# A change to a kernel

A Trainium2 kernel in raw Bass. Each change is traced through the code before it is run; then its result is given, and at the end why.

## The kernel

This version passes the check below. Parts that the changes do not touch are left out, as marked.

~~~python
import math
from contextlib import ExitStack, contextmanager
import numpy as np
import concourse.bass as bass
from concourse import mybir
P = 128
F32 = mybir.dt.float32
BF16 = mybir.dt.bfloat16
F16 = mybir.dt.float16
I32 = mybir.dt.int32
U32 = mybir.dt.uint32
ALU = mybir.AluOpType
# ... lines 13 to 19 left out
HEAD = 16
PAIR_SWAP = [i ^ 1 for i in range(32)]
class Chain:
    def __init__(self, eng, sem, base=0):
        self.eng, self.sem, self.base, self.n = eng, sem, base, 0
    def step(self, ins):
        ins.then_inc(self.sem, 1)
        self.n += 1
    def wait(self):
        self.eng.wait_ge(self.sem, self.base + self.n)
@contextmanager
def signals(nc, prefix):
    held = []
    def sem(name):
        held.append(nc.alloc_semaphore(f"{prefix}{name}"))
        return held[-1]
    yield sem
    with nc.Block() as block:
        @block.gpsimd
        def _(pool):
            pool.dma_reset()
            numbers = sorted(one.num for one in held)
            starts = [n for n in numbers if n - 1 not in numbers]
            for first in starts:
                last = first
                while last + 1 in numbers:
                    last += 1
                pool.sem_clear(range(first, last + 1))
    for one in held:
        nc.release_semaphore(one)
def flamingo_gated_stack(nc, x, fside_sq, ctx, fside_pos, g_xattn, g_ffn, gate_w, gate_b, W1, W2, W3,
                         Ws1, Ws2, Ws3, Wq, Wkv, Wout, bout, router_w, w1, w2, w3, out, upto=9):
    NB, S, D = x.shape
    TB = S // P
    NT = NB * TB
    DC = D // P
    I0 = ctx.shape[2]
    with ExitStack() as top:
        X = top.enter_context(nc.sbuf_tensor("X", [P, NT, D], F32))
        identf = top.enter_context(nc.sbuf_tensor("identf", [P, P], F32))
        identb = top.enter_context(nc.sbuf_tensor("identb", [P, P], BF16))
        tg = top.enter_context(nc.sbuf_tensor("tg", [P, 4], F32))
        ln_eps = top.enter_context(nc.sbuf_tensor("ln_eps", [P, 1], F32))
        PS = top.enter_context(nc.psum_tensor("PS", [P, 8, 512], F32))
        tables = nc.dram_tensor("rope_tables", (NB, P, 2, S), F32).ap()
        k_raw = nc.dram_tensor("k_raw", (NB * DC, P, S), F32).ap()
        k_parts = nc.dram_tensor("k_parts", (NB, 3, D, S), BF16).ap()
        v_dram = nc.dram_tensor("v_units", (NB, DC, P, TB, (P // HEAD) * 2 * HEAD), F32).ap()
        l0_xattn(nc, X, PS, identf, identb, tg, ln_eps, x, fside_sq, ctx, g_xattn, g_ffn, fside_pos, Wkv, tables, k_raw, v_dram)
# ... lines 69 to 77 stand in the diff
             tables_dram, k_raw, v_dram):
    NB, S, D = x.shape
    TB, DC = S // P, D // P
    I0 = ctx.shape[2]
    IC = I0 // P
    with ExitStack() as s:
        def sb(name, shape, dt=F32):
            return s.enter_context(nc.sbuf_tensor(name, shape, dt))
        sem = s.enter_context(signals(nc, "l0_"))
        class Linear:
            def __init__(self, n, k, xin, win, banks):
# ... lines 89 to 139 left out
        side = SideJobs(nc, sb, sem, PS, identf, ctx, fside_pos, Wkv, tables_dram, k_raw, v_dram)
# ... lines 141 to 149 left out
        steps = sem("vector_steps")
# ... lines 151 to 160 left out
        block = s.enter_context(nc.Block())
        @block.sync
        def _(sp):
            sp.dma_start(X[:, 0:TB, :], x_v[:, 0:TB, :]).then_inc(x_loaded[0], 16)
            sp.dma_start(guw[:], fside_v[0]).then_inc(up.w_loaded, 16)
            sp.dma_start(dw[:], ctx_v[0]).then_inc(down.w_loaded, 16)
            sp.dma_start(gates[:, 0:2], g_xattn.partition_broadcast(P)).then_inc(gates_loaded, 16)
            sp.dma_start(gates[:, 2:4], g_ffn.partition_broadcast(P)).then_inc(gates_loaded, 16)
            side.sync_start(sp)
            sp.dma_start(X[:, TB:, :], x_v[:, TB:, :]).then_inc(x_loaded[1], 16)
            with sp.Fori(1, NB) as b:
                sp.wait_ge(up.scales_ready, b)
                sp.dma_start(guw[:], fside_v[bass.ds(b, 1)].rearrange("a p t d -> p (a t) d")).then_inc(up.w_loaded, 16)
                side.sync_load(sp, b)
                sp.wait_ge(down.scales_ready, b)
                sp.dma_start(dw[:], ctx_v[bass.ds(b, 1)].rearrange("a p t d -> p (a t) d")).then_inc(down.w_loaded, 16)
                side.sync_store(sp, b - 1)
            side.sync_store(sp, NB - 1)
            side.sync_end(sp)
        @block.gpsimd
        def _(pool):
            pool.memset(identf[:], 0.0).then_inc(consts_ready, 1)
            pool.memset(identb[:], 0.0).then_inc(consts_ready, 1)
            pool.memset(ln_eps[:], LN_EPS).then_inc(consts_ready, 1)
            pool.wait_ge(consts_ready, 3)
            for m in (identf, identb):
                pool.affine_select(out=m[:], in_=m[:], compare_op=ALU.not_equal, fill=1.0, base=0,
                                   pattern=[[-1, P]], channel_multiplier=1).then_inc(consts_ready, 1)
            side.pool(pool)
# ... lines 190 to 235 left out
        def _(pe):
            pe.wait_ge(consts_ready, 5)
            side.tensor_start(pe)
            def batch(b, first, last):
                pe_linear(pe, b, up, (0, 1, 2, 3), first)
                pe_linear(pe, b, down, (4, 5, 6, 7), first)
                side.tensor_end(pe, b)
            batches(pe, batch)
# ... lines 244 to 260 left out
        def _(act):
            act.wait_ge(gates_loaded, 32)
            nc.scalar.activation(tg[:], gates[:], ACT.Tanh).then_inc(tg_ready, 1)
            act.wait_ge(consts_ready, 5)
            side.scalar_start(act)
            def root(b):
                act.wait_ge(var_ready, b + 1)
                nc.scalar.activation(sd[:], mv[:, :, 1], ACT.Sqrt, bias=ln_eps[:]).then_inc(sd_ready, 1)
            def batch(b, first, last):
                act_linear(act, b, up, (0, 1, 2), first)
                side.scalar(act, b, 3, first)
                for t in range(TB):
                    act.wait_ge(hs_ready, b * TB + t + 1)
                    nc.scalar.activation(silu_g[:, t, :], hs[:, t, 0:I0], ACT.Silu).then_inc(silu_ready, 1)
                act_linear(act, b, down, (4, 5, 6), first)
                if not last:
                    root(b + 1)
                side.scalar(act, b, 7, first)
            root(0)
            batches(act, batch)
        def vector_scales(v, b, L, ch, meanwhile=(None, None)):
# ... lines 282 to 287 left out
            ch.wait()
            ch.step(nc.vector.tensor_scalar(L.amax[:], L.amax[:], QUANT_EPS, None, ALU.max))
            ch.wait()
            ch.step(nc.vector.reciprocal(L.inv_w[:], L.amax[:, L.kc:]))
            ch.wait()
            nc.vector.tensor_tensor(L.ratio[:], L.amax[:, 0:L.kc], L.inv_w[:], ALU.mult).then_inc(L.ratio_ready, 1)
            v.wait_ge(L.root_ready, b + 1)
            ch.step(nc.vector.tensor_scalar(L.s_col[:], L.root[:], QUANT_EPS, None, ALU.max))
            ch.wait()
# ... lines 297 to 300 left out
            ch.wait()
            ch.step(nc.vector.tensor_reduce(L.row_max[:, 0:4], L.xs[:], AX.X, ALU.max, apply_absolute_value=True))
            ch.step(nc.vector.tensor_reduce(L.row_max[:, 4:8], L.ws[:], AX.X, ALU.max, apply_absolute_value=True))
            ch.wait()
            ch.step(nc.vector.tensor_scalar(L.scale[:], L.row_max[:], QUANT_EPS, 1.0 / QMAX, ALU.max, ALU.mult))
            ch.wait()
# ... lines 307 to 310 left out
            ch.wait()
# ... lines 312 to 323 left out
        def _(v):
            v.wait_ge(x_loaded[0], 16)
            STATS, SCALES, Y = TB + 1, 14, TB - 1
            def rows(b, t):
                return X[:, bass.ds(b * TB + t, 1), :].rearrange("p a d -> p (a d)")
            def norm_steps(b):
# ... lines 330 to 333 left out
                def normalize():
                    ch.wait()
# ... lines 336 to 341 left out
                    ch.wait()
# ... lines 343 to 347 left out
            def batch(b, first, last):
# ... lines 349 to 352 left out
                for t in range(TB):
                    v.wait_ge(up.product_done, b * TB + t + 1)
                    nc.vector.scalar_tensor_tensor(hs[:, t, :], PS[:, t, :], up.scale[:, t:t + 1], up.wsc_row[:],
                                                   ALU.mult, ALU.mult).then_inc(hs_ready, 1)
# ... lines 357 to 370 left out
                nc.vector.scalar_tensor_tensor(xb.rearrange("p t d -> p (t d)"), y[:].rearrange("p t d -> p (t d)"),
                                               tg[:, 0:1], xb.rearrange("p t d -> p (t d)"), ALU.mult, ALU.add).then_inc(x_updated, 1)
# ... lines 373 to 379 left out
class Moe:
    def __init__(self, name, tokens, experts, inner, dt):
        self.name, self.E, self.I, self.dt = name, experts, inner, dt
        self.IC = inner // P
        self.NT = tokens // P
        self.tiles = -(-(2 * self.NT + experts - 1) // (2 * UNROLL)) * 2 * UNROLL
UNROLL = 4
class Weights:
    FILLS, RING = 6, 4
    def __init__(self, nc, sb, sem, PS, identf, W13, W2, W1_d, W2_d, W3_d, Ws1, Ws2, Ws3):
        self.nc, self.PS, self.identf, self.W13, self.W2 = nc, PS, identf, W13, W2
        self.E, self.I, self.D = W1_d.shape
        self.IC, self.DC = self.I // P, self.D // P
        assert self.DC + self.IC == self.FILLS and 2 * self.I == 512
        self.raw13 = sb("raw13", [P, 2 * self.IC, self.D])
        self.raw2 = sb("raw2", [P, self.DC, self.I])
        self.loaded13, self.loaded2 = sem("loaded13"), sem("loaded2")
        self.filled, self.taken = sem("filled"), sem("fill_taken")
        rows = "(t p) d -> p t d"
        self.sources = [(Ws1.rearrange(rows, p=P), Ws3.rearrange(rows, p=P), Ws2.rearrange(rows, p=P))]
        self.sources += [(W1_d[e].rearrange(rows, p=P), W3_d[e].rearrange(rows, p=P), W2_d[e].rearrange(rows, p=P))
                         for e in range(self.E)]
# ... lines 402 to 420 left out
        for m, block in enumerate(blocks):
# ... lines 422 to 425 left out
        which = (n - 1) % (self.E + 1)
# ... lines 427 to 429 left out
def moe_front(nc, X, PS, identf, ln_eps, moe, router_w, before, ones_b, gate_b, softmax_first, weights, pos,
              tile_set, token_of, xn_dram, shared=None, load_weights=None):
    NB, TB = moe.NT // 4, 4
    D = X.shape[2]
    DC, E, I, IC = D // P, moe.E, moe.I, moe.IC
    with ExitStack() as s:
        def sb(name, shape, dt=F32):
            return s.enter_context(nc.sbuf_tensor(f"{moe.name}r_{name}", shape, dt))
        sem = s.enter_context(signals(nc, f"{moe.name}_"))
# ... lines 439 to 450 left out
        gate_b_row = sb("gate_b", [P, E])
# ... lines 452 to 466 left out
        steps = sem("norm_steps")
        xn_v = xn_dram.rearrange("(b t p) d -> b p t d", p=P, t=TB)
        router = Router(nc, sb, sem, PS[:, 4, :], moe, before, ones_b, logits, gate_b_row, softmax_first, weights, pos,
                        tile_set, token_of, xh[:].rearrange("p t d -> p (t d)").bitcast(F16))
        if shared:
            W13, W2, tgate, raw = shared
            turned = Weights(nc, sb, sem, PS, identf, W13, W2, *raw)
# ... lines 474 to 506 left out
        block = s.enter_context(nc.Block())
        @block.sync
        def _(sp):
            sp.dma_start(rw[:], router_w).then_inc(rw_loaded, 16)
            if gate_b is not None:
                sp.dma_start(gate_b_row[:], gate_b.partition_broadcast(P)).then_inc(gb_loaded, 16)
                sp.wait_ge(gb_loaded, 16)
            if shared:
                turned.sync(sp)
            else:
                for b in range(NB):
                    store(sp, b)
                sp.wait_ge(xn_stored, 16 * NB)
        @block.vector
        def _(v):
            ch = Chain(v, steps)
            def norm(b):
                for t in range(TB):
                    ch.step(nc.vector.bn_stats(stats[:, t, :], X[:, b * TB + t, :]))
                ch.wait()
# ... lines 527 to 531 left out
                ch.wait()
# ... lines 533 to 566 left out
        def _(act):
# ... lines 568 to 572 left out
            def root(b):
                act.wait_ge(var_ready, b + 1)
                nc.scalar.activation(sd[:], mv[:, :, 1], ACT.Sqrt, bias=ln_eps[:]).then_inc(sd_ready, 1)
# ... lines 576 to 593 left out
            def take_z(j):
# ... lines 595 to 597 left out
                nc.scalar.activation(Z[j % TB][:], PS[:, 7, :], ACT.Copy, scale=tgate).then_inc(z_ready, 1)
            def tile(j):
# ... lines 600 to 603 left out
                nc.scalar.copy(UP[j % 2][:], PS[:, 5, I:2 * I]).then_inc(silu_ready, 1)
# ... lines 605 to 609 left out
                nc.scalar.copy(HT[j % 2][:].rearrange("p c n -> p (c n)"), PS[:, 6, 0:I]).then_inc(HT_ready, 1)
# ... lines 611 to 613 left out
        def _(pool):
            router.pool_start(pool)
            if shared:
                store(pool, 0)
            def gate(j):
                pool.wait_ge(silu_ready, j + 1)
                if j >= 2:
                    pool.wait_ge(h_turned, j - 1)
                nc.gpsimd.tensor_tensor(H[j % 2][:], SG[j % 2][:], UP[j % 2][:], ALU.mult).then_inc(gated, 1)
            if load_weights:
                load_weights(pool)
            if shared:
                for b in range(NB):
                    if b < LAST:
                        store(pool, b + 1)
                    for t in range(TB):
                        gate(b * TB + t)
                pool.wait_ge(xn_stored, 16 * NB)
        @block.tensor
        def _(pe):
# ... lines 634 to 688 left out
class Router:
    def __init__(self, nc, sb, sem, bank, moe, before, ones_b, logits, gate_b_row, softmax_first, weights, pos,
                 tile_set, token_of, onehot):
        self.nc, self.bank, self.moe, self.before, self.ones_b, self.logits = nc, bank, moe, before, ones_b, logits
        self.gate_b_row, self.softmax_first, self.weights, self.pos = gate_b_row, softmax_first, weights, pos
        self.tile_set, self.token_of = tile_set, token_of
        E, NT, R = moe.E, moe.NT, moe.tiles
        by_tile = self.by_tile = [P, NT, E]
        self.top = sb("top", [P, 2, NT])
# ... lines 698 to 734 left out
        self.steps = sem("route_steps")
# ... lines 736 to 740 left out
    def pool_start(self, pool):
        moe = self.moe
# ... lines 743 to 745 left out
        pool.iota(self.tile_iota[:], pattern=[[1, moe.tiles]], base=0, channel_multiplier=0, **exact).then_inc(self.iotas_ready, 1)
# ... lines 747 to 757 left out
    def scalar_place(self, act):
        act.wait_ge(self.placed, 1)
        self.nc.scalar.copy(self.token_of[:], self.bank[:, 0:self.moe.tiles]).then_inc(self.token_of_ready, 1)
# ... lines 761 to 768 left out
    def tensor(self, pe):
# ... lines 770 to 773 left out
        self.nc.tensor.matmul(self.bank[:, n:2 * n], self.ones_b[:], m, start=True, stop=True).then_inc(self.ranks_done, 1)
    def vector(self, v):
        nc, E, NT, R = self.nc, self.moe.E, self.moe.NT, self.moe.tiles
        ch = Chain(v, self.steps)
        def do(ins):
            ch.step(ins)
            ch.wait()
# ... lines 781 to 788 left out
        if self.softmax_first:
            do(nc.vector.tensor_reduce(self.top[:, 0, :], self.logits[:], AX.X, ALU.max))
            nc.vector.tensor_tensor(self.rank[:], self.logits[:], over_e(self.top[:, 0, :]), ALU.subtract).then_inc(self.shifted, 1)
# ... lines 792 to 810 left out
        else:
            v.wait_ge(self.mask_ready, 1)
            nc.vector.tensor_tensor(self.first[:], self.top[:, 1, :], self.top[:, 0, :], ALU.subtract).then_inc(self.shifted, 1)
# ... lines 814 to 842 left out
        ch.wait()
# ... lines 844 to 848 left out
        ch.wait()
        nc.vector.tensor_copy(self.pos[:], self.posf[:]).then_inc(self.slots_ready, 1)
# ... lines 851 to 856 left out
class KeyRotation:
    LAG = 1
    STEPS = 7
    def __init__(self, nc, sb, sem, k_raw, tables_dram, k_parts):
        self.nc, self.k_raw, self.tables_dram, self.k_parts = nc, k_raw, tables_dram, k_parts
        self.NB, _, _, self.S = tables_dram.shape
        self.units = k_raw.shape[0]
        self.DC = self.units // self.NB
        self.tab = sb("rotation", [P, self.NB, 2, self.S])
        self.raw = [sb(f"k_raw{k}", [P, 1, self.S]) for k in range(2)]
        self.swapped = sb("k_swapped", [P, 1, self.S])
        self.parts = [sb(f"k_parts{k}", [P, 3, self.S], BF16) for k in range(2)]
        self.tab_loaded = sem("rotation_loaded")
        self.raw_loaded = [sem(f"k_raw_loaded{k}") for k in range(2)]
        self.cut = sem("k_cut")
        self.parts_stored = [sem(f"k_parts_stored{k}") for k in range(2)]
        self.steps = sem("k_steps")
    def at(self, group, turn, lag):
        half = turn // 2 - lag
        batch, chunk = group + half // self.DC, half % self.DC
        number = batch * self.DC + chunk
        if isinstance(number, int) and not 0 <= number < self.units:
            return None
        return number, batch, chunk
    def sync_start(self, sp):
        sp.dma_start(self.tab[:], self.tables_dram.rearrange("b p k s -> p b k s")).then_inc(self.tab_loaded, 16)
    def sync(self, sp, group, turn):
# ... lines 884 to 886 left out
        if unit:
# ... lines 888 to 890 left out
            sp.dma_start(self.raw[k][:, 0, :], self.k_raw[bass.ds(m, 1)].rearrange("a p s -> p (a s)")).then_inc(self.raw_loaded[k], 16)
# ... lines 892 to 900 left out
    def vector(self, v, group, turn):
# ... lines 902 to 907 left out
        ch = Chain(v, self.steps, m * self.STEPS)
        if turn % 2 == 0:
# ... lines 910 to 914 left out
            ch.wait()
            ch.step(nv.tensor_tensor(raw, raw, self.tab[:, bass.ds(b, 1), 0, :], ALU.mult))
            ch.step(nv.tensor_tensor(swapped, swapped, self.tab[:, bass.ds(b, 1), 1, :], ALU.mult))
            ch.wait()
            ch.step(nv.tensor_tensor(raw, raw, swapped, ALU.add))
        else:
            ch.n = 4
            ch.wait()
# ... lines 923 to 925 left out
            ch.wait()
            ch.step(nv.tensor_tensor(raw, raw, parts[:, 0:1, :], ALU.subtract))
            ch.wait()
            ch.step(nv.tensor_copy(parts[:, 1:2, :], raw))
            ch.wait()
            nv.tensor_tensor(parts[:, 2:3, :], raw, parts[:, 1:2, :], ALU.subtract).then_inc(self.cut, 1)
def expert_tiles(nc, PS, ident, moe, W13, W2, tile_set, token_of, xn_dram, y_dram, keys=None):
    I, IC, T, dt = moe.I, moe.IC, moe.tiles, moe.dt
    D = xn_dram.shape[1]
# ... lines 935 to 938 left out
    with ExitStack() as s:
        def sb(name, shape, dt=F32):
            return s.enter_context(nc.sbuf_tensor(f"{moe.name}_{name}", shape, dt))
        sem = s.enter_context(signals(nc, f"{moe.name}_"))
# ... lines 943 to 966 left out
        block = s.enter_context(nc.Block())
# ... lines 968 to 996 left out
        def _(pool):
            def gather(j, k):
                if not (isinstance(j, int) and j < U):
                    pool.wait_ge(x_turned, j - U + 1)
                    pool.wait_ge(gathered[k], nth(j, k, 16) - 16)
                pool.tensor_copy(idx[:, k:k + 1], token_of[:, bass.ds(j, 1)]).then_inc(idx_ready, 1)
                pool.wait_ge(idx_ready, j + 1)
                pool.nop(nofuse=True)
                pool.indirect_dma_start(out=G[k][:], out_offset=None, in_=xn_dram,
                                        in_offset=bass.IndirectOffsetOnAxis(ap=idx[:, k:k + 1].bitcast(U32), axis=0)).then_inc(gathered[k], 16)
            pipelined(pool, [(gather, 0)])
        @block.tensor
        def _(pe):
# ... lines 1010 to 1054 left out
        def _(act):
            def copy_x(j, k):
                act.wait_ge(x_turned, j + 1)
                if not (isinstance(j, int) and j < U):
                    act.wait_ge(up_done, j - U + 1)
                src = PS[:, k % 2, 0:D // 2].bitcast(dt) if narrow else PS[:, k % 2, :]
                nc.scalar.copy(GT[k][:].rearrange("p c n -> p (c n)"), src).then_inc(GT_ready, 1)
            def silu(j, k):
                if narrow:
                    act.wait_ge(h13_ready, j + 1)
                    src = H13[k][:, 0:I]
                else:
                    act.wait_ge(up_done, j + 1)
                    src = PS[:, 2 + k % 2, 0:I]
                if not (isinstance(j, int) and j < U):
                    act.wait_ge(h_ready, j - U + 1)
                nc.scalar.activation(SG[k][:], src, ACT.Silu).then_inc(silu_ready, 1)
            def copy_y(j, k):
                act.wait_ge(y_done, j + 1)
                if not (isinstance(j, int) and j < U):
                    act.wait_ge(y_stored[k], nth(j, k, 16) - 16)
                nc.scalar.copy(Y[k][:], PS[:, 6 + k % 2, :]).then_inc(y_ready, 1)
            pipelined(act, [(copy_x, 0), (silu, 1), (copy_y, th + 1)])
        @block.vector
        def _(v):
            def round_h(j, k):
                v.wait_ge(up_done, j + 1)
                if not (isinstance(j, int) and j < U):
                    v.wait_ge(h_ready, j - U + 1)
                nc.vector.tensor_copy(H13[k][:], PS[:, 2 + k % 2, 0:2 * I]).then_inc(h13_ready, 1)
            def gate(j, k):
                v.wait_ge(silu_ready, j + 1)
                if not (isinstance(j, int) and j < U):
                    v.wait_ge(h_turned, j - U + 1)
                if narrow:
                    v.wait_ge(h13_ready, j + 1)
                up_half = H13[k][:, I:] if narrow else PS[:, 2 + k % 2, I:2 * I]
                nc.vector.tensor_tensor(H[k][:], SG[k][:], up_half, ALU.mult).then_inc(h_ready, 1)
            def copy_h(j, k):
                v.wait_ge(h_turned, j + 1)
                if not (isinstance(j, int) and j < U):
                    v.wait_ge(y_done, j - U + 2)
                src = PS[:, 4 + k % 2, 0:I // 2].bitcast(dt) if narrow else PS[:, 4 + k % 2, 0:I]
                nc.vector.tensor_copy(HT[k][:].rearrange("p c n -> p (c n)"), src).then_inc(HT_ready, 1)
            pipelined(v, ([(round_h, 1)] if narrow else []) + [(gate, 1), (copy_h, th)],
                      (lambda group, i: key_work.vector(v, group, i)) if keys else None)
        @block.sync
        def _(sp):
            def store(j, k):
                sp.wait_ge(y_ready, j + 1)
                sp.dma_start(y_v[bass.ds(j, 1)].rearrange("a p d -> p (a d)"), Y[k][:]).then_inc(y_stored[k], 16)
            if keys:
                key_work.sync_start(sp)
            pipelined(sp, [(store, th + 1)], (lambda group, i: key_work.sync(sp, group, i)) if keys else None)
            if keys:
# ... lines 1110 to 1162 stand in the diff
        @block.gpsimd
        def _(pool):
            pool.memset(before[:], 1.0).then_inc(ready, 1)
            pool.memset(ones_b[:], 1.0).then_inc(ready, 1)
            pool.wait_ge(ready, 2)
# ... lines 1168 to 1193 stand in the diff
                [("v", 0), ("v", 1)], [], [("v", 2)], [("v", 3)])
    JOBS = [job for slot in SCHEDULE for job in slot]
    WAVES = 17
    def __init__(self, nc, sb, sem, PS, identf, ctx, fside_pos, Wkv, tables_dram, k_raw, v_dram):
        self.nc, self.bank, self.identf = nc, PS[:, self.BANK, :], identf
        self.fside_pos, self.Wkv, self.tables_dram, self.k_raw, self.v_dram = fside_pos, Wkv, tables_dram, k_raw, v_dram
        self.NB, self.S, C = ctx.shape
        self.NPOS = fside_pos.shape[2]
        self.CC, self.TB, self.D = C // P, self.S // P, Wkv.shape[1] // 2
        self.DC, self.NH = self.D // P, self.D // HEAD
        S = self.S
# ... lines 1205 to 1208 left out
        self.pos = sb("pos", [1, S, self.NPOS])
# ... lines 1210 to 1238 left out
    def sync_start(self, sp):
        sp.dma_start(self.wkv[:], self.Wkv.rearrange("(c p) n -> p c n", p=P)).then_inc(self.wkv_loaded, 16)
        sp.dma_start(self.cin[:], self.ctx_v[0]).then_inc(self.ctx_loaded, 16)
        sp.dma_start(self.pos[:], self.fside_pos[0:1]).then_inc(self.ctx_loaded, 16)
    def sync_load(self, sp, b):
        sp.wait_ge(self.made, self.count(b - 1, "r", 0))
        sp.dma_start(self.cin[:], self.ctx_v[bass.ds(b, 1)].rearrange("a p t c -> p (a t) c")).then_inc(self.ctx_loaded, 16)
        sp.dma_start(self.pos[:], self.fside_pos[bass.ds(b, 1)]).then_inc(self.ctx_loaded, 16)
    def sync_store(self, sp, b):
        for c in range(self.DC):
            sp.wait_ge(self.taken, self.count(b, "k", c))
            sp.dma_start(self.k_raw[bass.ds(b * self.DC + c, 1)].rearrange("a p s -> p (a s)"), self.kf[:, c, :]).then_inc(self.k_stored, 16)
# ... lines 1251 to 1315 left out
    def pool(self, pool):
# ... lines 1317 to 1332 left out
        def batch(b, first):
            ch = Chain(pool, self.steps_wave, b * self.WAVES)
            def do(ins):
                ch.step(ins)
                ch.wait()
# ... lines 1338 to 1342 left out
            for k, quarter in ((0, 0.25), (1, 0.0)):
                rest = self.rest[:, k, :]
                do(g.tensor_scalar(self.turns[:], self.ang[:], 1 / (2 * math.pi), quarter, ALU.mult, ALU.add))
                do(g.tensor_scalar(self.turns[:], self.turns[:], ROUNDER, ROUNDER, ALU.add, ALU.subtract))
                src = self.ang[:]
                for c in (TWO_PI_HI, TWO_PI_MID, TWO_PI_LO):
                    do(g.tensor_scalar(self.whole[:], self.turns[:], -c, 0.0, ALU.mult, ALU.add))
# ... lines 1350 to 1358 left out
            g.tensor_scalar(self.tab[:, 1, :], self.tab[:, 1, :], self.cols[:, 1:2], None, ALU.mult).then_inc(self.tab_ready, 1)
            pool.wait_ge(self.tab_ready, b + 1)
            pool.nop(nofuse=True)
            pool.dma_start(self.tables_dram[bass.ds(b, 1)].rearrange("a p k s -> p (a k) s"), self.tab[:]).then_inc(self.tab_stored, 16)
# ... lines 1363 to 1366 left out
def rotate_and_cut(eng, ch, src, swapped, turned, tab, n, parts, ready):
    cos = tab[:, 0, :].unsqueeze(1).to_broadcast([P, n, 512])
    sin = tab[:, 1, :].unsqueeze(1).to_broadcast([P, n, 512])
    ch.step(eng.tensor_tensor(turned, src, cos, ALU.mult))
    ch.step(eng.tensor_tensor(swapped, swapped, sin, ALU.mult))
    ch.wait()
    ch.step(eng.tensor_tensor(turned, turned, swapped, ALU.add))
    ch.wait()
    ch.step(eng.tensor_scalar(parts[0], turned, 1.0, 0.0, ALU.mult, ALU.add))
    ch.wait()
    ch.step(eng.tensor_tensor(turned, turned, parts[0], ALU.subtract))
    ch.wait()
# ... lines 1379 to 1385 stand in the diff
    Q_PART = (0, 0, 1, 1, 0, 2)
    K_PART = (0, 1, 0, 1, 2, 0)
    SLOTS = len(Q_PART)
    KR = SLOTS * HEAD
    RING = 4
    NU = NB * DC
    assert DC == RING
    q_parts = nc.dram_tensor("a_q_parts", (NU, 3, P, S), BF16).ap()
    m_rows = nc.dram_tensor("a_m_rows", (NU, 3 * HU, S), BF16).ap()
    with ExitStack() as s:
        def sb(name, shape, dt=F32):
            return s.enter_context(nc.sbuf_tensor(f"a_{name}", shape, dt))
        sem = s.enter_context(signals(nc, "a_"))
# ... lines 1399 to 1405 left out
        E = [sb(f"E{k}", [P, 4, S]) for k in range(2)]
# ... lines 1407 to 1414 left out
        parts = sb("parts", [P, 3, S], BF16)
        top = sb("top", [P, HU, TB])
        ntop = sb("ntop", [P, TB, HU])
        mcut = sb("mcut", [P, TB, 3, HU], BF16)
        mT = sb("mT", [3 * HU, S], BF16)
        OT = sb("OT", [P, S])
# ... lines 1421 to 1426 stand in the diff
        tab_loaded = sem("tab_loaded")
        kv_loaded = [sem(f"kv_loaded{k}") for k in range(RING)]
        q_stored = sem("q_stored")
        m_stored = sem("m_stored")
        m_loaded = sem("m_loaded")
        job_done = sem("job_done")
# ... lines 1433 to 1456 left out
        def is_unit(b, c):
            return not isinstance(b, int) or 0 <= 4 * b + c < NU
        def is_batch(b):
            return not isinstance(b, int) or 0 <= b < NB
        def before(b, c, n):
# ... lines 1462 to 1467 left out
        def jobs(b, c, slot):
# ... lines 1469 to 1478 left out
            add(4, "o", before(b, c, 1), 1)
            add(8, "a", before(b, c, 1))
            add(10, "m", before(b, c, -1))
# ... lines 1482 to 1506 left out
        def max_heads(b, c):
            return [(before(b, c, -1), 4 + st) if st < 4 else (before(b, c, -2), st - 4) for st in range(8)]
        def n_max(unit, h, pair):
            b, c = unit
            return b * (DC * HU * 2) + c * HU * 2 + h * 2 + pair + 1
        def n_st(unit, step, h):
# ... lines 1513 to 1518 stand in the diff
        def _(sp):
            sp.dma_start(wq[:], Wq.rearrange("(c p) n -> p c n", p=P)).then_inc(w_loaded, 16)
            sp.dma_start(wo[:], Wout.rearrange("(c p) n -> p c n", p=P)).then_inc(w_loaded, 16)
            sp.dma_start(tbias[:], bout.partition_broadcast(P)).then_inc(w_loaded, 16)
            def turn(b, c):
                unit = before(b, c, -3)
# ... lines 1525 to 1527 left out
                if unit[1] == 0:
                    if not is_first(unit):
                        sp.wait_ge(parts_ready, n_unit(unit) - 1)
                    sp.dma_start(tab[0][:], tables_dram[bass.ds(unit[0], 1)].rearrange("a p k s -> p (a k) s")).then_inc(tab_loaded, 16)
                if not is_first(unit, RING):
                    sp.wait_ge(pv_done, n_unit(unit, 8) - RING * 8)
                for i, part in enumerate(K_PART):
                    sp.dma_start(K6[k][i * HEAD:(i + 1) * HEAD], k_parts[bass.ds(unit[0], 1), part, k * P:(k + 1) * P, :]
                                 .rearrange("a (h d) s -> d (a h) s", d=HEAD)).then_inc(kv_loaded[k], 16)
                sp.dma_start(V[k][:].rearrange("p t h d -> p (t h d)"), v_dram[bass.ds(unit[0], 1), k].rearrange("a p t n -> p (a t n)")).then_inc(kv_loaded[k], 16)
                sp.wait_ge(parts_ready, n_unit(unit))
                u_q = q_parts[bass.ds(unit[0] * DC + k, 1)]
                sp.dma_start(u_q.rearrange("a i p s -> p (a i) s"), parts[:]).then_inc(q_stored, 16)
                sp.wait_ge(q_stored, n_unit(unit, 16))
                for i, part in enumerate(Q_PART):
                    sp.dma_start(Q6[k][i * HEAD:(i + 1) * HEAD], q_parts[bass.ds(unit[0] * DC + k, 1), part]
                                 .rearrange("a (h d) s -> d (a h) s", d=HEAD)).then_inc(q_loaded[k], 16)
            turns(sp, turn)
        @block.gpsimd
# ... lines 1547 to 1554 stand in the diff
                    pool.wait_ge(tab_loaded, (q[0] + 1) * 16)
                    if not is_first(q):
                        pool.wait_ge(q_stored, n_unit(q, 16) - 16)
                    rotate_and_cut(nc.gpsimd, Chain(pool, steps_rotate, (n_unit(q) - 1) * ROTATE), qf[:], swapped[:], qf[:],
                                   tab[0], 1, [parts[:, i:i + 1, :] for i in range(3)], parts_ready)
                unit = before(b, c, -1)
# ... lines 1561 to 1563 left out
                row = m_rows[bass.ds(unit[0] * DC + unit[1], 1)]
# ... lines 1565 to 1572 left out
        @block.tensor
        def _(pe):
# ... lines 1575 to 1577 left out
            def do(kind, unit, extra):
                b, c = unit
                if kind == "x":
                    pe.wait_ge(xh_ready, b + 1)
                    for t in range(TB):
                        last = nc.tensor.transpose(B[:, t * P:(t + 1) * P], xh[:, t, extra * P:(extra + 1) * P], identf[:])
# ... lines 1584 to 1675 left out
        def _(act):
            act.wait_ge(w_loaded, 48)
            def turn(b, c):
# ... lines 1679 to 1715 left out
                for step in range(8):
                    if c == 0 and step == 3 and is_batch(b + 1):
                        act.wait_ge(var_ready, b + 2)
                        nc.scalar.activation(sd[:], mv[:, :, 1], ACT.Sqrt, bias=ln_eps[:]).then_inc(sd_ready, 1)
# ... lines 1720 to 1722 left out
                    if step == 0:
                        take_sum(before(b, c, 1), 1)
                    if step == 4:
                        take_sum((b, c), 0)
                    slot(2 * step + 1)
            turns(act, turn)
        @block.vector
        def _(v):
# ... lines 1731 to 1746 stand in the diff
                        at(t, stat)
                    def aggregate():
                        chn.wait()
                        v.nop(nofuse=True)
                        for t in range(TB):
                            last = nc.vector.bn_aggr(mv[:, t, :], stats[:, t, :])
                        last.then_inc(var_ready, 1)
                    def normalize():
                        v.wait_ge(sd_ready, nb + 1)
                        chn.step(nc.vector.reciprocal(rstd[:], sd[:]))
                        chn.wait()
                        if not (isinstance(nb, int) and nb == 0):
                            v.wait_ge(xT_ready, nb * DC)
                        for t in range(TB):
                            last = nc.vector.tensor_scalar(xh[:, t, :], X[:, bass.ds(nb * TB + t, 1), :].rearrange("p a d -> p (a d)"),
                                                           mv[:, t, 0:1], rstd[:, t:t + 1], ALU.subtract, ALU.mult)
                        last.then_inc(xh_ready, 1)
                    def add_bias():
                        v.wait_ge(xh_ready, nb + 1)
                        nc.vector.tensor_tensor(X[:, bass.ds(nb * TB, TB), :], X[:, bass.ds(nb * TB, TB), :],
                                                tbias[:].unsqueeze(1).to_broadcast([P, TB, D]), ALU.add).then_inc(bias_added, 1)
                        v.wait_ge(bias_added, nb + 1)
                    at(4, aggregate)
                    at(8, normalize)
                    at(12, add_bias)
                q = before(b, c, -3)
                if is_unit(*q):
# ... lines 1774 to 1777 left out
                    at(2, swap)
                m = before(b, c, -1)
                if is_unit(*m):
                    chm = Chain(v, steps_max, (n_unit(m) - 1) * MAXCUT)
                    def cut_max():
# ... lines 1783 to 1786 left out
                        chm.wait()
                        chm.step(nc.vector.tensor_copy(mcut[:, :, 0, :], ntop[:]))
                        chm.wait()
                        chm.step(nc.vector.tensor_tensor(ntop[:], ntop[:], mcut[:, :, 0, :], ALU.subtract))
                        chm.wait()
                        chm.step(nc.vector.tensor_copy(mcut[:, :, 1, :], ntop[:]))
                        chm.wait()
# ... lines 1794 to 1796 left out
                def outs(n):
                    for kind, unit, extra in jobs(b, c, n):
                        if kind == "o":
# ... lines 1800 to 1803 left out
                            cho.wait()
# ... lines 1805 to 1807 left out
                            nc.vector.tensor_tensor(attn[:, :, lo:lo + 4 * HEAD].rearrange("p t (h d) -> p t h d", d=HEAD),
                                                    o[:, :, :, 0:HEAD], rsum[:].to_broadcast([P, TB, 4, HEAD]), ALU.mult).then_inc(o_normed, 1)
                            v.wait_ge(o_normed, n_unit(unit, 2) - 1 + extra)
                        if kind == "p":
                            v.wait_ge(projected, unit[0] * TB + extra + 1)
                            xt = X[:, bass.ds(unit[0] * TB + extra, 1), :].rearrange("p a d -> p (a d)")
                            nc.vector.scalar_tensor_tensor(xt, PS[:, 7, :], tgate, xt, ALU.mult, ALU.add).then_inc(x_added, 1)
                heads = max_heads(b, c)
                for n in range(16):
                    unit, h = heads[n // 2]
                    pair = n % 2
                    if is_unit(*unit):
                        v.wait_ge(scored, n_max(unit, h, pair))
                        nc.vector.tensor_reduce(top[:, h, 2 * pair:2 * pair + 2], PS[:, 2 * pair:2 * pair + 2, :], AX.X, ALU.max).then_inc(maxed, 1)
# ... lines 1822 to 1826 left out
def l1_ffn(nc, X, PS, identf, identb, tg, ln_eps, before, ones_b, router_w, w1, w2, w3, out):
    E, D, I = w1.shape
    NT, DC = X.shape[1], D // P
    moe = Moe("f1", NT * P, E, I, BF16)
    with ExitStack() as s:
        def sb(name, shape, dt=F32):
            return s.enter_context(nc.sbuf_tensor(f"f1_{name}", shape, dt))
        W13 = sb("W13", [P, E, DC, 2 * I], BF16)
        W2T = sb("W2", [P, E, 1, D], BF16)
        weights = sb("weights", [P, 2, NT])
        pos = sb("pos", [P, 2, NT], I32)
        tile_set = sb("tile_set", [P, moe.tiles], I32)
        token_of = sb("token_of", [P, moe.tiles], I32)
        xn = nc.dram_tensor("f1_xn", (NT * P, D), BF16).ap()
        ys = nc.dram_tensor("f1_y", (moe.tiles * P, D), BF16).ap()
        with signals(nc, "f1w_") as sem:
            w_loaded = sem("w_loaded")
            def load_weights(pool):
                for e in range(E):
                    for m, w in enumerate((w1, w3)):
                        pool.dma_start(W13[:, e, :, m * I:(m + 1) * I], w[e].rearrange("(c p) i -> p c i", p=P)).then_inc(w_loaded, 16)
                pool.dma_start(W2T[:, :, 0, :], w2.rearrange("e i d -> i e d")).then_inc(w_loaded, 16)
                pool.wait_ge(w_loaded, 16 * (2 * E + 1))
# ... lines 1850 to 1856 stand in the diff
def kernel(**inputs):
    import numpy as _np
    import concourse.bacc as _bacc
    from concourse import mybir as _mybir
    from concourse.bass_utils import run_bass_kernel_spmd as _run
    nc = _bacc.Bacc("TRN2", target_bir_lowering=False, num_devices=1)
    arrays, args = {}, []
    for name in _INS:
        a = _np.ascontiguousarray(inputs[name])
        arrays[f"in_{name}_dram"] = a
        args.append(nc.dram_tensor(f"in_{name}_dram", a.shape, _mybir.dt.from_np(a.dtype), kind="ExternalInput").ap())
    x = inputs['x']
    args.append(nc.dram_tensor("out_dram", x.shape, _mybir.dt.from_np(_np.dtype('float32')), kind="ExternalOutput").ap())
# ... lines 1870 to 1872 left out
~~~

## The check

Each version is built for the chip and then run in the instruction-level simulator with its race detector on. The run must end, and the outputs must be finite and agree with the reference within bounds. A version can fail by a data race, a semaphore race, a deadlock, NaN or inf, wrong values, a read of memory that it has not written, or a refusal by the build. The simulator fills memory that was never written with NaN and refuses most reads of bytes that still belong to an earlier tile. The race detector takes semaphore waits and drains, with what follows from them, as order. Queue order serves between TensorE's matmuls and transposes, except in the row-tile case below; on another engine it does not order a compute instruction's write after an earlier compute instruction's read, whatever the distance. It also counts as data races, when nothing orders them, two engines on one PSUM bank and 32-partition quadrant, reads included; two matmuls from different row tiles of one tiling mode into one bank and quadrant; and two Pool instructions in which different Q7 cores both read or both write the same 16 partitions, the cores being counted from each operand's start partition. A wait on an engine's compute instruction covers its earlier compute instructions. Most reads of SBUF or PSUM bytes last written under another tensor's name are refused, padding included.

## Change 1, to the kernel above

~~~diff
--- before.py
+++ after.py
@@ -69,9 +69,14 @@
         before = top.enter_context(nc.sbuf_tensor("before", [P, P], BF16))
         ones_b = top.enter_context(nc.sbuf_tensor("ones_b", [P, P], BF16))
         counting_constants(nc, before, ones_b)
-        l0_ffn(nc, X, PS, identf, tg, ln_eps, before, ones_b, gate_w, gate_b, W1, W2, W3, Ws1, Ws2, Ws3, k_raw, tables, k_parts)
+        weights = top.enter_context(nc.sbuf_tensor("l0_weights", [P, 2, NT], F32))
+        pos = top.enter_context(nc.sbuf_tensor("l0_pos", [P, 2, NT], I32))
+        ys = nc.dram_tensor("f0_y", (l0_moe(NT, W1.shape[0], W1.shape[1]).tiles * P, D), F32).ap()
+        l0_ffn(nc, X, PS, identf, tg, ln_eps, before, ones_b, gate_w, gate_b, W1, W2, W3, Ws1, Ws2, Ws3, k_raw, tables, k_parts,
+               weights, pos, ys)
         if upto >= 2:
-            attention(nc, X, PS, identf, identb, tg, ln_eps, tg[:, 1:2], Wq, Wout, bout, tables, k_parts, v_dram)
+            attention(nc, X, PS, identf, identb, tg, ln_eps, tg[:, 1:2], Wq, Wout, bout, tables, k_parts, v_dram,
+                      (weights, pos, ys, tg[:, 2:3]))
         if upto >= 3:
             l1_ffn(nc, X, PS, identf, identb, tg, ln_eps, before, ones_b, router_w, w1, w2, w3, out)
 def l0_xattn(nc, X, PS, identf, identb, tg, ln_eps, x, fside_sq, ctx, g_xattn, g_ffn, fside_pos, Wkv,
@@ -1110,53 +1115,59 @@
                 key_work.sync_end(sp)
             for k in range(U):
                 sp.wait_ge(y_stored[k], 16 * (T // U))
-def combine(nc, X, moe, weights, pos, tgate, y_dram, out=None):
-    D = X.shape[2]
+class Combine:
+    def __init__(self, nc, sb, sem, X, dt, weights, pos, tgate, y_dram, ring):
+        self.nc, self.X, self.weights, self.pos, self.tgate, self.y_dram, self.ring = nc, X, weights, pos, tgate, y_dram, ring
+        self.NT, D = X.shape[1], X.shape[2]
+        self.rows = [[sb(f"rows{k}_{r}", [P, D], dt) for k in range(2)] for r in range(ring)]
+        self.tw = sb("tw", [P, 2, self.NT])
+        self.tw_ready = sem("tw_ready")
+        self.fetched = [sem(f"fetched{r}") for r in range(ring)]
+        self.tile_added = sem("tile_added")
+        self.steps = sem("combine_steps")
+    def pool(self, pool, t):
+        r = t % self.ring
+        if t >= self.ring:
+            pool.wait_ge(self.tile_added, t - self.ring + 1)
+        for k in range(2):
+            pool.indirect_dma_start(out=self.rows[r][k][:], out_offset=None, in_=self.y_dram,
+                                    in_offset=bass.IndirectOffsetOnAxis(ap=self.pos[:, k, t:t + 1].bitcast(U32), axis=0),
+                                    ).then_inc(self.fetched[r], 16)
+    def vector_start(self, v):
+        self.nc.vector.tensor_scalar(self.tw[:], self.weights[:], self.tgate, None, ALU.mult).then_inc(self.tw_ready, 1)
+        v.wait_ge(self.tw_ready, 1)
+    def vector(self, v, t):
+        r, x = t % self.ring, self.X[:, t, :]
+        ch = Chain(v, self.steps, t)
+        v.wait_ge(self.fetched[r], 32 * (t // self.ring + 1))
+        ch.step(self.nc.vector.scalar_tensor_tensor(x, self.rows[r][0][:], self.tw[:, 0, t:t + 1], x, ALU.mult, ALU.add))
+        ch.wait()
+        self.nc.vector.scalar_tensor_tensor(x, self.rows[r][1][:], self.tw[:, 1, t:t + 1], x, ALU.mult, ALU.add).then_inc(self.tile_added, 1)
+def combine_and_store(nc, X, moe, weights, pos, tgate, y_dram, out):
     NT = moe.NT
     with ExitStack() as s:
         def sb(name, shape, dt=F32):
-            return s.enter_context(nc.sbuf_tensor(f"{moe.name}_{name}", shape, dt))
-        sem = s.enter_context(signals(nc, f"{moe.name}_"))
-        R = 4
-        rows = [[sb(f"rows{k}_{r}", [P, D], moe.dt) for k in range(2)] for r in range(R)]
-        tw = sb("tw", [P, 2, NT])
-        tw_ready = sem("tw_ready")
-        fetched = [sem(f"fetched{r}") for r in range(R)]
-        tile_added = sem("tile_added")
-        steps = sem("combine_steps")
-        if out is not None:
-            out_stored = sem("out_stored")
-            out_v = out.rearrange("b (t p) d -> p (b t) d", p=P)
+            return s.enter_context(nc.sbuf_tensor(f"{moe.name}c_{name}", shape, dt))
+        sem = s.enter_context(signals(nc, f"{moe.name}c_"))
+        rows = Combine(nc, sb, sem, X, moe.dt, weights, pos, tgate, y_dram, 4)
+        out_stored = sem("out_stored")
+        out_v = out.rearrange("b (t p) d -> p (b t) d", p=P)
         block = s.enter_context(nc.Block())
-        if out is not None:
-            @block.sync
-            def _(sp):
-                for t in range(1, NT, 2):
-                    sp.wait_ge(tile_added, t + 1)
-                    sp.dma_start(out_v[:, t - 1:t + 1, :], X[:, t - 1:t + 1, :]).then_inc(out_stored, 16)
-                sp.wait_ge(out_stored, 16 * (NT // 2))
+        @block.sync
+        def _(sp):
+            for t in range(1, NT, 2):
+                sp.wait_ge(rows.tile_added, t + 1)
+                sp.dma_start(out_v[:, t - 1:t + 1, :], X[:, t - 1:t + 1, :]).then_inc(out_stored, 16)
+            sp.wait_ge(out_stored, 16 * (NT // 2))
         @block.gpsimd
         def _(pool):
             for t in range(NT):
-                r = t % R
-                if t >= R:
-                    pool.wait_ge(tile_added, t - R + 1)
-                for k in range(2):
-                    pool.indirect_dma_start(out=rows[r][k][:], out_offset=None, in_=y_dram,
-                                            in_offset=bass.IndirectOffsetOnAxis(ap=pos[:, k, t:t + 1].bitcast(U32), axis=0),
-                                            ).then_inc(fetched[r], 16)
+                rows.pool(pool, t)
         @block.vector
         def _(v):
-            nc.vector.tensor_scalar(tw[:], weights[:], tgate, None, ALU.mult).then_inc(tw_ready, 1)
-            v.wait_ge(tw_ready, 1)
-            ch = Chain(v, steps)
+            rows.vector_start(v)
             for t in range(NT):
-                r = t % R
-                v.wait_ge(fetched[r], 32 * (t // R + 1))
-                ch.step(nc.vector.scalar_tensor_tensor(X[:, t, :], rows[r][0][:], tw[:, 0, t:t + 1], X[:, t, :], ALU.mult, ALU.add))
-                ch.wait()
-                nc.vector.scalar_tensor_tensor(X[:, t, :], rows[r][1][:], tw[:, 1, t:t + 1], X[:, t, :], ALU.mult, ALU.add).then_inc(tile_added, 1)
-            v.wait_ge(tile_added, NT)
+                rows.vector(v, t)
 def counting_constants(nc, before, ones_b):
     with signals(nc, "counting_") as sem, nc.Block() as block:
         ready = sem("ready")
@@ -1168,26 +1179,24 @@
             pool.affine_select(out=before[:], in_=before[:], compare_op=ALU.is_gt, fill=0.0, base=0,
                                pattern=[[1, P]], channel_multiplier=-1).then_inc(ready, 1)
             pool.wait_ge(ready, 3)
+def l0_moe(tiles, experts, inner):
+    return Moe("f0", tiles * P, experts, inner, F32)
 def l0_ffn(nc, X, PS, identf, tg, ln_eps, before, ones_b, gate_w, gate_b, W1, W2, W3, Ws1, Ws2, Ws3,
-           k_raw, tables_dram, k_parts):
+           k_raw, tables_dram, k_parts, weights, pos, ys):
     E, I, D = W1.shape
     NT = X.shape[1]
-    moe = Moe("f0", NT * P, E, I, F32)
+    moe = l0_moe(NT, E, I)
     with ExitStack() as s:
         def sb(name, shape, dt=F32):
             return s.enter_context(nc.sbuf_tensor(f"f0_{name}", shape, dt))
         W13 = sb("W13", [P, E + 1, D // P, 2 * I])
         W2T = sb("W2", [P, E + 1, moe.IC, D])
-        weights = sb("weights", [P, 2, NT])
-        pos = sb("pos", [P, 2, NT], I32)
         tile_set = sb("tile_set", [P, moe.tiles], I32)
         token_of = sb("token_of", [P, moe.tiles], I32)
         xn = nc.dram_tensor("f0_xn", (NT * P, D), F32).ap()
-        ys = nc.dram_tensor("f0_y", (moe.tiles * P, D), F32).ap()
         moe_front(nc, X, PS, identf, ln_eps, moe, gate_w, before, ones_b, gate_b, True, weights, pos, tile_set, token_of, xn,
                   shared=(W13, W2T, tg[:, 2:3], (W1, W2, W3, Ws1, Ws2, Ws3)))
         expert_tiles(nc, PS, identf, moe, W13, W2T, tile_set, token_of, xn, ys, (k_raw, tables_dram, k_parts))
-        combine(nc, X, moe, weights, pos, tg[:, 2:3], ys)
 class SideJobs:
     BANK = 5
     SCHEDULE = ([("x", 0), ("x", 1), ("r", 0), ("k", 0)], [], [("k", 1)], [("k", 2), ("k", 3)],
@@ -1379,7 +1388,7 @@
     ch.step(eng.tensor_scalar(parts[1], turned, 1.0, 0.0, ALU.mult, ALU.add))
     ch.wait()
     eng.tensor_tensor(parts[2], turned, parts[1], ALU.subtract).then_inc(ready, 1)
-def attention(nc, X, PS, identf, identb, tg, ln_eps, tgate, Wq, Wout, bout, tables_dram, k_parts, v_dram):
+def attention(nc, X, PS, identf, identb, tg, ln_eps, tgate, Wq, Wout, bout, tables_dram, k_parts, v_dram, routed):
     NT, D = X.shape[1], X.shape[2]
     NB, TB, DC, S = NT // 4, 4, D // P, 512
     HU = P // HEAD
@@ -1421,6 +1430,8 @@
         rsum = sb("rsum", [P, TB, 4, 1])
         attn = sb("attn", [P, TB, D])
         attnT = sb("attnT", [P, DC, S])
+        weights, pos, ys, ffn_gate = routed
+        rows = Combine(nc, sb, sem, X, F32, weights, pos, ffn_gate, ys, 2)
         w_loaded = sem("w_loaded")
         tbias_ready = sem("tbias_ready")
         ones_ready = sem("ones_ready")
@@ -1513,6 +1524,12 @@
             b, c = unit
             return b * (DC * 32) + c * 32 + step * 4 + h + 1
         block = s.enter_context(nc.Block())
+        def tiles_to_add(b, c):
+            if isinstance(b, int) and b == -1:
+                return [TB + 2 * c, TB + 2 * c + 1]
+            if isinstance(b, int) and b == 0:
+                return [3 * TB + c]
+            return []
         def is_first(unit, n=1):
             return isinstance(unit[0], int) and 4 * unit[0] + unit[1] - n < 0
         @block.sync
@@ -1547,8 +1564,12 @@
         def _(pool):
             for k in range(RING):
                 pool.memset(K6[k][KR:KR + 3], 1.0).then_inc(ones_ready, 1)
+            for t in range(TB):
+                rows.pool(pool, t)
             ROTATE = 6
             def turn(b, c):
+                for t in tiles_to_add(b, c):
+                    rows.pool(pool, t)
                 q = before(b, c, -3)
                 if is_unit(*q):
                     pool.wait_ge(swapped_ready, n_unit(q))
@@ -1731,16 +1752,22 @@
             v.wait_ge(w_loaded, 48)
             nc.vector.tensor_scalar(tbias[:], tbias[:], tgate, None, ALU.mult).then_inc(tbias_ready, 1)
             v.wait_ge(tbias_ready, 1)
+            rows.vector_start(v)
+            for t in range(TB):
+                rows.vector(v, t)
             NORM, MAXCUT = TB + 1, 4
             def turn(b, c):
                 tasks = {n: [] for n in range(16)}
                 def at(n, fn):
                     tasks[n].append(fn)
+                for i, t in enumerate(tiles_to_add(b, c)):
+                    at(10 + 4 * i, lambda t=t: rows.vector(v, t))
                 if c == 0 and is_batch(b + 1):
                     nb = b + 1
                     chn = Chain(v, steps_norm, nb * NORM)
                     for t in range(TB):
                         def stat(t=t):
+                            v.wait_ge(rows.tile_added, nb * TB + t + 1)
                             if t == 0 and not (isinstance(nb, int) and nb == 0):
                                 v.wait_ge(sd_ready, nb)
                             chn.step(nc.vector.bn_stats(stats[:, t, :], X[:, bass.ds(nb * TB + t, 1), :].rearrange("p a d -> p (a d)")))
@@ -1850,7 +1877,7 @@
             moe_front(nc, X, PS, identf, ln_eps, moe, router_w, before, ones_b, None, False, weights, pos, tile_set, token_of, xn,
                       load_weights=load_weights)
         expert_tiles(nc, PS, identb, moe, W13, W2T, tile_set, token_of, xn, ys)
-        combine(nc, X, moe, weights, pos, tg[:, 3:4], ys, out)
+        combine_and_store(nc, X, moe, weights, pos, tg[:, 3:4], ys, out)
 _INS = ['x', 'fside_BxS2xS2_0', 'ctx_1024', 'fside_BxSx2_0', 'g_xattn', 'g_ffn', 'L0_ffn_gate_w', 'L0_ffn_gate_b',
         'L0_ffn_W1', 'L0_ffn_W2', 'L0_ffn_W3', 'L0_ffn_Ws1', 'L0_ffn_Ws2', 'L0_ffn_Ws3', 'L1_xattn_Wq', 'L1_xattn_Wkv',
         'L1_xattn_Wout', 'L1_xattn_bout', 'L1_ffn_router_w', 'L1_ffn_w1', 'L1_ffn_w2', 'L1_ffn_w3']
~~~

### Trace

1. The hunks, in order.
- Top level: `l0_weights` and `l0_pos` become top-level SBUF tensors, `f0_y` is created there, and all three go to `l0_ffn` and `attention`.
- `combine` becomes a class `Combine` (rows ring, `tw`, `tw_ready`, `fetched`, `tile_added`, `combine_steps`) plus `combine_and_store`, which drops `v.wait_ge(tile_added, NT)`.
- `l0_moe` is added; `l0_ffn` loses its combine.
- `attention` gets `routed`, a ring of 2 and `tiles_to_add`. Pool gathers before and inside turns, Vector adds before and inside turns, and `stat` waits on `tile_added`.
- `l1_ffn` calls `combine_and_store`.

2. Who writes the moved buffers? `self.pos` is written by `tensor_copy(self.pos[:], self.posf[:])` in the router, under the new top-level handle, and `weights` goes the same way. Both writers sit in the Block of `moe_front`, two Blocks before attention. `f0_y` is stored by SP in `expert_tiles`, which ends with `sp.wait_ge(y_stored[k], 16 * (T // U))`. All data has landed when that Block ends. `l0_moe(NT, W1.shape[0], W1.shape[1])` gives E and I as in `E, I, D = W1.shape`, so the `tiles` count is the same. Nothing frees `l0_pos` before the gathers. This closes.

3. Space. Attention grows by four [P, 512] F32 rows, 8 KiB, plus `tw` at 2*16*4 = 128 bytes. Printed or inferable residents are X 32 KiB, E 16 KiB, V 16 KiB, Q6 and K6 64 KiB, Wq and Wo 16 KiB, and `attn`, `attnT`, `xh` and its transpose 32 KiB, with some smaller ones. The full list is left out, but these stand below 208 KiB. In `l0_ffn` the 256 bytes only move. In `l1_ffn` 256 bytes are added.

4. `Combine` with ring 4 in l1. Tile t waits `fetched[r]` for 32*(t//4+1), as before. `Chain(v, self.steps, t)` starts at base t; its one step raises the semaphore to t+1 and the wait asks for t+1. For t = 0, 7 and 15 the values are 1, 8 and 16, so the counts agree. The removed final wait on Vector: SP still waits `tile_added >= 16` at t = 15 and then `out_stored`, so the last add is complete before the Block ends.

5. Ring of 2 in attention. Pool prologue: t = 0 and 1 are issued freely, t = 2 waits `tile_added >= 1`, t = 3 waits 2. Vector takes t = 0 with `fetched[0] >= 32`, t = 1 with `fetched[1] >= 32`, t = 2 with 64 on slot 0, t = 3 with 64 on slot 1. Can an increment of tile 2 satisfy the wait of tile 0? The gathers of tile 2 are issued only after tile 0 was added, so 32 means both gathers of tile 0 in full. The Trainium skill's DMA page says that of two DMAs in flight sharing one semaphore, one can fill the count that is waited for from the other; here the total of both is what is waited for. The WAR on `rows[r]` is covered too: `tile_added` is on the second add, and a wait on it covers the first add before it.

6. Are the turns that add tiles traced with Python ints? The body of `turns` is left out. `is_first(unit, RING)` only recognises ints, and at turn (0, 0) the sync unit `before(0, 0, -3)` is number 3, which must be recognised to skip the `pv_done` wait. Hence b = 0 is an int, and b = -1 must be one for `is_unit` to drop the negative units. `tiles_to_add` gives b = -1: 4,5 / 6,7 / 8,9 / 10,11; b = 0: 12, 13, 14, 15. With the prologue's 0 to 3 this is each of 16 tiles once, ascending. The input shape is not printed; the schedule fits NB = 4.

7. Do the added tiles precede their readers? Turn (-1, 0) has nb = 0 and waits 1 to 4, reached in the prologue. Turn (0, 0) has nb = 1 and waits 5 to 8; count 12 has been reached by the end of (-1, 3). Turn (1, 0) has nb = 2 and waits up to 12, with 16 reached after (0, 3). Turn (2, 0) waits up to 16. `normalize` and `add_bias` come behind the stats, through `sd_ready` and `xh_ready`. Within a batch, add_bias at slot 12 of (-1, 0) touches tiles 0-3, while slots 10 and 14 touch 4 and 5. In turn (0, 0) it touches 4-7, while slot 10 touches 12. The projection adds start on tiles long since combined. These are disjoint.

8. Could Pool and Vector wait on each other? Pool at (-1, 0): t = 4 waits 3, t = 5 waits 4; both come from the prologue. At (-1, 1): t = 6 waits 5, t = 7 waits 6; Vector reaches 6 at slot 14 of (-1, 0), whose slots need only tiles 4 and 5. At (-1, 3): t = 10 and 11 wait 9 and 10, reached in (-1, 2). At (0, 0): t = 12 waits 11. At (0, 3): t = 15 waits 14, that is tile 13 from turn (0, 1). Every Pool wait on `tile_added` points to an earlier Vector turn or the prologue.

9. The other direction: Vector at slot 10 of turn (b, c) needs gathers issued at the start of Pool's turn, thus Pool's previous turn complete. At (0, 0), Pool's turn (-1, 3) must finish rotating (0, 2) and moving the max rows of (0, 0). The rotation needs `swapped_ready`, from slot 2 of Vector's turn (-1, 3). The max rows come from the "m" job at slot 10 of that same turn, after `cut_max`. Part of those waits is left out, but the printed scheduling puts them in the previous turn. In (-1, 2), Vector's slots 8 to 15 wait `scored` of unit (0, 0), whose Q6 comes from Pool's rotation in (-1, 1) and SP's loads. No cycle appears.

10. Semaphores and operands. `tile_added` and `combine_steps` are incremented by Vector alone and in order, so the wait at `nb * TB + t + 1`, register-held in the loop, cannot be met by a different increment. `tw` is written and waited on through `tw_ready` before use. `scalar_tensor_tensor` has both tensors at partition 0 in SBUF. The `lambda t=t` binds its tile. `ones_ready` memsets precede the gathers, so a wait on `ones_ready` is not held by them. Names carry the `a_` and `f1c_` prefixes.

11. Weighing: no printed line yields a fault. The riskiest new accesses are the `bn_stats` read of X beside deferred adds, closed by `v.wait_ge(rows.tile_added, nb * TB + t + 1)`, and the ring reuse, closed by `pool.wait_ge(self.tile_added, t - self.ring + 1)`. The remaining doubt is a cycle through unprinted waits in the turns, or the unprinted space total. The forecast is that the version passes.

Verdict before the run: it passes the check (chance of passing: 85 in 100).

### Result

The version passed the check.

## Why change 1 passed

A near version failed with a data race:

~~~text
RaceCondition: Single-core race (core 0)
READ(X) without proper synchronization with prior op WRITE(X) which is DVE instruction #600, but this READ is only synchronized with DVE instructions through #599.
[cut]
~~~

From that version to this one:

~~~diff
--- before.py
+++ after.py
@@ -1768,4 +1768,5 @@
                     for t in range(TB):
                         def stat(t=t):
+                            v.wait_ge(rows.tile_added, nb * TB + t + 1)
                             if t == 0 and not (isinstance(nb, int) and nb == 0):
                                 v.wait_ge(sd_ready, nb)
~~~

The riskiest place is the first batch's normalisation. The old `combine` ended with `v.wait_ge(tile_added, NT)` in its own Block. Now `rows.vector(v, t)` runs for tiles 0 to 3 just before `turn`, whose `stat` reads the same rows of `X` with `bn_stats`. Each tile's second `scalar_tensor_tensor` increments only `tile_added`; `ch.wait()` inside `Combine.vector` covers the first add and everything earlier. So the second adds of tiles 0 to 2 are covered by the next tile's `ch.wait()`, and that of tile 3 by nothing.

`v.wait_ge(rows.tile_added, nb * TB + t + 1)` closes it: for nb = 0, t = 3 it asks for 4, which tile 3's second add supplies. The near version differs by that line alone, and its message has a read of `X` synchronised only through DVE #599 while #600 wrote it. The pair is likely tile 3's second add and its `bn_stats`; the message does not name the tile. Tiles 4 to 15 are added in earlier turns, with further `ch.wait()` calls or later waits behind them.

The deciding rule, that Vector queue order does not order a read after a write, comes from the message and the Trainium skill's VectorE page, whose DRAIN warning reports stale same-engine reads measured on trn2. This kernel on a chip is not run.

The trace in hindsight. Steps 7 and 11 decided it: the waits 1 to 4 for nb = 0, and the named `tile_added` wait before `bn_stats`. Neither singled out tile 3 as the uncovered one.

Step 3 is false in "Attention grows by four [P, 512] F32 rows, 8 KiB, plus `tw`": `l0_weights` and `l0_pos` also stay resident, so the growth is 8192 + 128 + 256 = 8576 bytes. Step 6 is false in "must be recognised to skip the `pv_done` wait": by the use of `n_unit` for `q_stored`, unit 3 would ask for 32 - 32 = 0, which holds at once.

Steps 6 and 9 rested on left-out lines (`turns`, `before`, the job waits), and step 3 on an unprinted list. The pass settles the space and cycle doubts.

To carry over. When an add on Vector is moved next to a Vector read of the same tensor and its old closing wait goes, check that a wait or an explicit drain covers the last add before that read, because the chain's inner wait covers only what came before that add.
